# A change to a kernel

A Trainium2 kernel in raw Bass. Each change is traced through the code before it is run; then its result is given, and at the end why.

## The inputs

From the reference program:

~~~python
kernel_name = 'mk_dlrm_tower_d1_rec_r8_1bdcd7'
~~~

The reference program's inputs, by name, type and shape:

~~~text
dense_ctx: float32 [1024, 16]
ids: int32 [1024, 39]
tbl_0: float32 [1250, 16]
tbl_1: float32 [1250, 16]
tbl_2: float32 [12500, 16]
tbl_3: float32 [1000, 16]
tbl_4: float32 [12500, 16]
tbl_5: float32 [1000, 16]
tbl_6: float32 [1000, 16]
tbl_7: float32 [1250, 16]
tbl_8: float32 [1000, 16]
tbl_9: float32 [12500, 16]
tbl_10: float32 [1250, 16]
tbl_11: float32 [1250, 16]
tbl_12: float32 [1000, 16]
tbl_13: float32 [12500, 16]
tbl_14: float32 [1000, 16]
tbl_15: float32 [1000, 16]
tbl_16: float32 [12500, 16]
tbl_17: float32 [1250, 16]
tbl_18: float32 [1000, 16]
tbl_19: float32 [1250, 16]
tbl_20: float32 [12500, 16]
tbl_21: float32 [125000, 16]
tbl_22: float32 [1000, 16]
tbl_23: float32 [12500, 16]
tbl_24: float32 [12500, 16]
tbl_25: float32 [1250, 16]
tbl_26: float32 [12500, 16]
tbl_27: float32 [1250, 16]
tbl_28: float32 [12500, 16]
tbl_29: float32 [125000, 16]
tbl_30: float32 [125000, 16]
tbl_31: float32 [12500, 16]
tbl_32: float32 [125000, 16]
tbl_33: float32 [125000, 16]
tbl_34: float32 [1250, 16]
tbl_35: float32 [12500, 16]
tbl_36: float32 [125000, 16]
tbl_37: float32 [125000, 16]
tbl_38: float32 [12500, 16]
W_top1: float32 [272, 512]
b_top1: float32 [512]
W_top2: float32 [512, 256]
b_top2: float32 [256]
W_top3: float32 [256, 1]
L0_rec_w0: float32 [39, 39, 128]
L0_rec_w1: float32 [39, 64, 128]
L0_rec_w2: float32 [39, 64, 128]
L0_rec_b0: float32 [128]
L0_rec_b1: float32 [128]
L0_rec_b2: float32 [128]
~~~

## The kernel

This version passes the check below.

~~~python
import concourse.bass as bass
from concourse import mybir
from contextlib import ExitStack
BATCH, FIELDS, DIM = 1024, 39, 16
LAYER = 128
NEXT = LAYER // 2
BLOCK = 64
BLOCKS = BATCH // BLOCK
COLS = BLOCK * DIM
BANK = 512
PAIRS = (FIELDS + 1) // 2
SHIFTS = FIELDS // 2 + 1
PER = 3
T0 = -(-SHIFTS // PER)
T1 = -(-FIELDS * NEXT // 128)
ROWS0 = PER * FIELDS
LAST0 = (SHIFTS - PER * (T0 - 1)) * FIELDS
REPEATS = 5
SROWS = REPEATS * FIELDS
STEP = 2 * T1 + T0
REST = T1 - T0
SHIFT = [11 * t % FIELDS for t in range(T1)]
TWIN = T1 - 1
assert sorted((SHIFT[t] + 25 * half) % FIELDS for t in range(T1) for half in range(2)) == sorted([0] + [*range(FIELDS)])
TOP1, TOP2 = 512, 256
TILES1, TILES2 = TOP1 // 128, TOP2 // 128
HALVES = BATCH // BANK
AT_ONCE = 128 // DIM
GROUPS = -(-PAIRS // AT_ONCE)
KINDS = ["GFFGFFF", "GFFGF" * 2 + "GFHGF" + "GFFGF", "GFFGF" + "GFFGF" + "GFHGF" + "GFFGF"]
SHORT = 12
TILES = [list(range(T0)),
         list(range(T0)) + list(range(T0, T0 + 5)) + [TWIN] + list(range(T0 + 5, TWIN)),
         list(range(T0, T1)) + list(range(T0))]
assert all(ts[SHORT] == TWIN for ts in TILES[1:])
assert all(k.count("H") == 1 and k[SHORT] == "H" for k in KINDS[1:])
SPLITS = [[t for t, k in enumerate(ks) if k != "F"] for ks in KINDS]
FULLS = [[t for t, k in enumerate(ks) if k == "F"] for ks in KINDS]
SPLIT_AT = [0, len(SPLITS[0]), len(SPLITS[0]) + len(SPLITS[1])]
FULL_AT = [0, len(FULLS[0]), len(FULLS[0]) + len(FULLS[1])]
N_SPLIT = sum(map(len, SPLITS))
N_FULL = sum(map(len, FULLS))
PRODS, PARTS = 6, 4
ORDER = [(1, t) for t in range(T1)] + [(0, t) for t in range(T0)] + [(2, t) for t in range(T1)]
L1, L0, L2 = 0, T1, T1 + T0
KIND = [KINDS[l][t] for l, t in ORDER]
def rows(l, t):
    if l == 0:
        return ROWS0 if t < T0 - 1 else LAST0
    return 128
def field_at(l, t, p):
    shift = SHIFT[TILES[l][t]]
    if l and TILES[l][t] == TWIN:
        p = p % NEXT
    return (p + shift) % FIELDS
def tile_slot(parity, tile):
    return parity * T0 + tile if tile < T0 else T0 + tile
PROLOGUE = -1
LAST = BLOCKS - 1
def is_step(n, m):
    return isinstance(n, int) and n == m
def executed(n):
    js = range(L0, L2) if is_step(n, PROLOGUE) else range(STEP)
    return [j for j in js if not (is_step(n, LAST) and L0 <= j < L2)]
def reached(n, j, kinds):
    of_step = sum(k in kinds for k in KIND)
    if is_step(n, PROLOGUE):
        return sum(KIND[i] in kinds for i in range(L0, j + 1))
    prologue = sum(k in kinds for k in KINDS[0])
    if j < 0:
        return n * of_step + prologue - sum(k in kinds for k in KIND[STEP + j + 1:])
    return n * of_step + prologue + sum(KIND[i] in kinds for i in executed(n) if i <= j)
def earlier(n, j):
    return [i for i in reversed(executed(n)) if i < j] + list(range(-1, -STEP - 1, -1))
def product_slot(j):
    return j % PRODS
def product_before(n, j):
    return next(i for i in earlier(n, j) if product_slot(i % STEP) == product_slot(j))
def part_slot(j):
    return sum(k != "F" for k in KIND[:j]) % PARTS
def parts_before(n, j):
    return next(i for i in earlier(n, j) if KIND[i] != "F" and part_slot(i % STEP) == part_slot(j))
def build(nc, ids, base, table, w0, w0t, w1, w2, b0, b1, b2, dense, wt1, bt1, wt2, bt2, wt3, out):
    f32, f32r, i32 = mybir.dt.float32, mybir.dt.float32r, mybir.dt.int32
    ALU = mybir.AluOpType
    ACT = mybir.ActivationFunctionType
    AX = mybir.AxisListType
    x0_rows = nc.dram_tensor("x0_rows", [BLOCKS, SROWS, COLS], f32, kind="Internal").ap()
    with ExitStack() as ctx:
        def sb(name, shape, dt=f32):
            return ctx.enter_context(nc.sbuf_tensor(name, shape, dt))
        def ps(name):
            return ctx.enter_context(nc.psum_tensor(name, [128, COLS], f32))
        def sem(name):
            return ctx.enter_context(nc.semaphore(name))
        rows_idx = sb("rows_idx", [128, BLOCKS * PAIRS], i32)
        base_sb = sb("base_sb", [128, BLOCKS * PAIRS], i32)
        block_idx = [sb(f"block_idx{p}", [128, PAIRS], i32) for p in range(2)]
        emb = [sb(f"emb{p}", [128, PAIRS * DIM]) for p in range(2)]
        ident = sb("ident", [128, 128])
        x0T = sb("x0T", [128, GROUPS, 128])
        stack_at = nc.sbuf_base
        x0_stack = sb("x0_stack", [128, COLS])
        SLOTS = 2 * T0 + REST
        x0_tiles = sb("x0_tiles", [128, SLOTS, COLS])
        prod_at = nc.sbuf_base
        prod = sb("prod", [128, PRODS, COLS])
        lo = nc.alloc_sbuf_tensor_at("lo", [128, PRODS, COLS], f32r, offset=prod_at)
        hi = sb("hi", [128, PARTS, COLS], f32r)
        direct01 = sb("direct01", [128, COLS])
        direct2 = sb("direct2", [128, COLS])
        logit01 = sb("logit01", [128, BLOCK + BATCH])
        logit2 = sb("logit2", [128, BLOCK + BATCH])
        wfull = sb("wfull", [128, N_FULL, LAYER])
        whi = sb("whi", [128, N_SPLIT, LAYER], f32r)
        wlo = sb("wlo", [128, N_SPLIT, LAYER], f32r)
        bias = sb("bias", [LAYER, 3])
        wt3_sb = sb("wt3_sb", [128, TOP2 // 128])
        bt1_sb = sb("bt1_sb", [128, TOP1 // 128])
        bt2_sb = sb("bt2_sb", [128, TOP2 // 128])
        acc = [ps("acc0"), ps("acc1")]
        xk = [ps("xk0"), ps("xk1")]
        STAGED = -(-(N_SPLIT + len(FULLS[0]) + T0) * LAYER // COLS)
        stage = x0_tiles[:, SLOTS - STAGED:SLOTS, :].rearrange("p t c -> p (t c)").rearrange("p (w s) -> p w s", s=LAYER)
        w_stage = stage[:, 0:N_SPLIT, :]
        w0f_stage = stage[:, N_SPLIT:N_SPLIT + len(FULLS[0]), :]
        w0t_stage = stage[:, N_SPLIT + len(FULLS[0]):N_SPLIT + len(FULLS[0]) + T0, :]
        pairs_r = nc.alloc_sbuf_tensor_at("pairs_r", [128, 1 + SLOTS, COLS], f32r, offset=stack_at)
        tiles_r = pairs_r[:, 1:, :]
        wt1_sb = x0_tiles[:, 0, :].rearrange("p (t n) -> p t n", n=TOP1)
        wt2_sb = x0_tiles[:, 1, :].rearrange("p (t n) -> p t n", n=TOP2)
        dense_sb = x0_tiles[0:DIM, 2, 0:BATCH]
        wt1d_sb = x0_tiles[0:DIM, 3, 0:TOP1]
        wt1_hi, wt1_lo = (pairs_r[:, p, :].rearrange("p (t n) -> p t n", n=TOP1) for p in (5, 6))
        wt2_hi, wt2_lo = (pairs_r[:, p, :].rearrange("p (t n) -> p t n", n=TOP2) for p in (7, 0))
        own = tile_slot(LAST % 2, 0)
        logits_r = [pairs_r[:, 1:3, :], tiles_r[:, own + 4:own + 6, :]]
        top1, top1_hi, top1_lo = ([place[:, 2 * T0 + 6 * c + p:2 * T0 + 6 * c + p + 2, :]
                                   .rearrange("p t (m s) -> p (t m) s", s=BANK) for c in range(HALVES)]
                                  for place, p in ((x0_tiles, 0), (tiles_r, 2), (tiles_r, 4)))
        top2 = x0_tiles[:, own:own + TILES2, :]
        y_sb = x0_tiles[0:1, own + 3, :]
        ids_loaded = sem("ids_loaded")
        idx_added = sem("idx_added")
        idx_ready = sem("idx_ready")
        rows_gathered = [sem(f"rows_gathered{p}") for p in range(2)]
        ident_zero = sem("ident_zero")
        ident_ready = sem("ident_ready")
        rows_transposed = sem("rows_transposed")
        rows_copied = sem("rows_copied")
        rows_written = sem("rows_written")
        rows_repeated = sem("rows_repeated")
        stack_loaded = sem("stack_loaded")
        tile_loaded = [sem(f"tile_loaded{q}") for q in range(SLOTS)]
        w0_loaded = sem("w0_loaded")
        w0_cleared = sem("w0_cleared")
        w0_summed = sem("w0_summed")
        w12_loaded = sem("w12_loaded")
        whi_ready = sem("whi_ready")
        wlo_ready = sem("wlo_ready")
        top_loaded = sem("top_loaded")
        bias_loaded = sem("bias_loaded")
        product_ready = sem("product_ready")
        hi_ready = sem("hi_ready")
        lo_ready_d = sem("lo_ready_d")
        lo_ready_g = sem("lo_ready_g")
        tile_used = sem("tile_used")
        xk_ready = [sem(f"xk{p}_ready") for p in range(2)]
        z_evacuated = [sem(f"z{l}_evacuated") for l in range(3)]
        direct2_cleared = sem("direct2_cleared")
        direct01_summed = sem("direct01_summed")
        direct2_summed = sem("direct2_summed")
        top_rounded = sem("top_rounded")
        top_split = sem("top_split")
        logits_rounded = sem("logits_rounded")
        logits_split = [sem(f"logits{c}_split") for c in range(HALVES)]
        top1_done = sem("top1_done")
        top1_rounded = sem("top1_rounded")
        top1_split = [sem(f"top1{c}_split") for c in range(HALVES)]
        top2_done = sem("top2_done")
        top2_ready = sem("top2_ready")
        y_done = sem("y_done")
        y_ready = sem("y_ready")
        y_stored = sem("y_stored")
        block = ctx.enter_context(nc.Block())
        def each_step(eng, step):
            with eng.Fori(0, BLOCKS // 2 - 1) as g:
                step(2 * g, 0)
                step(2 * g + 1, 1)
            step(LAST - 1, 0)
            step(LAST, 1)
        def top_bank(layer, c, m):
            bank = lambda z, i: z[:, i * BANK:(i + 1) * BANK]
            free, busy = accumulator(0, LAST % 2), accumulator(1, LAST % 2)
            if layer == 3:
                return bank(busy, c)
            places = ((free, xk[0]), (busy, xk[1])) if layer == 1 else ((free,), (xk[0],))
            return bank(places[c][m // 2], m % 2)
        def past_end(n, ahead):
            return isinstance(n, int) and n + ahead > LAST
        def accumulator(l, parity):
            return acc[1 - parity if l == 0 else parity]
        @block.sync
        def _(sp):
            def load_weights():
                n = len(SPLITS[0])
                sp.dma_start(w_stage[0:ROWS0, 0:n, :], w0[:, 0:n, :]).then_inc(w0_loaded, 16)
                sp.dma_start(w0f_stage[0:ROWS0, 0:len(FULLS[0]) - 1, :], w0[:, n:T0 - 1, :]).then_inc(w0_loaded, 16)
                sp.dma_start(w0f_stage[0:LAST0, len(FULLS[0]) - 1, :], w0[0:LAST0, T0 - 1, :]).then_inc(w0_loaded, 16)
                sp.dma_start(w0t_stage[0:ROWS0, 1:T0 - 1, :], w0t[:, 1:T0 - 1, :]).then_inc(w0_loaded, 16)
                sp.dma_start(w0t_stage[0:LAST0, T0 - 1, :], w0t[0:LAST0, T0 - 1, :]).then_inc(w0_loaded, 16)
                sp.wait_ge(w0_cleared, 1)
                sp.dma_start(w0t_stage[FIELDS:ROWS0, 0, :], w0t[FIELDS:ROWS0, 0, :]).then_inc(w0_loaded, 16)
                for l, b in enumerate((b0, b1, b2)):
                    sp.dma_start(bias[:, l:l + 1], b).then_inc(bias_loaded, 16)
                for l, w in ((1, w1), (2, w2)):
                    n, f = len(SPLITS[l]), len(FULLS[l])
                    sp.dma_start(w_stage[:, SPLIT_AT[l]:SPLIT_AT[l] + n, :],
                                 w[0:n * 128, :].rearrange("(t p) s -> p t s", p=128)).then_inc(w12_loaded, 16)
                    sp.dma_start(wfull[:, FULL_AT[l]:FULL_AT[l] + f, :],
                                 w[n * 128:, :].rearrange("(t p) s -> p t s", p=128)
                                 ).then_inc(w12_loaded, 16)
            def load_top():
                sp.dma_start(wt1_sb[0:NEXT, 0, :], wt1[NEXT:2 * NEXT, :]).then_inc(top_loaded, 16)
                sp.dma_start(wt1_sb[NEXT:128, 0, :], wt1[0:NEXT, :]).then_inc(top_loaded, 16)
                sp.dma_start(wt1_sb[:, 1, :], wt1[128:256, :]).then_inc(top_loaded, 16)
                sp.dma_start(wt1d_sb, wt1[256:256 + DIM, :]).then_inc(top_loaded, 16)
                sp.dma_start(wt2_sb, wt2.rearrange("(t p) n -> p t n", p=128)).then_inc(top_loaded, 16)
                sp.dma_start(wt3_sb[:, :], wt3).then_inc(top_loaded, 16)
                sp.dma_start(bt1_sb[:, :], bt1).then_inc(top_loaded, 16)
                sp.dma_start(bt2_sb[:, :], bt2).then_inc(top_loaded, 16)
                sp.dma_start(dense_sb, dense).then_inc(top_loaded, 16)
            def rows_ap(m, row, dims):
                return bass.AP(x0_rows.tensor, (m * SROWS + row) * COLS, dims)
            def write_rows(m):
                sp.wait_ge(rows_copied, m + 1)
                sp.nop(nofuse=True)
                for g in range(GROUPS):
                    first = g * AT_ONCE
                    for half in range(2):
                        fields = min(AT_ONCE, (PAIRS, FIELDS - PAIRS)[half] - first)
                        sp.dma_start(rows_ap(m, half * PAIRS + first, [[BLOCK, fields * DIM], [1, BLOCK]]),
                                     x0T[0:fields * DIM, g, half * BLOCK:(half + 1) * BLOCK]
                                     ).then_inc(rows_written, 16)
            def repeat_rows(m):
                sp.wait_ge(rows_written, 6 * 16 * (m + 1))
                sp.nop(nofuse=True)
                sp.dma_start(rows_ap(m, FIELDS, [[COLS, FIELDS], [FIELDS * COLS, REPEATS - 1], [1, COLS]]),
                             rows_ap(m, 0, [[COLS, FIELDS], [0, REPEATS - 1], [1, COLS]])
                             ).then_inc(rows_repeated, 16)
            def load_stack(m):
                sp.wait_ge(rows_repeated, 16 * (m + 1))
                sp.nop(nofuse=True)
                for g in range(PER):
                    sp.dma_start(x0_stack[g * FIELDS:(g + 1) * FIELDS, :], rows_ap(m, g, [[COLS, FIELDS], [1, COLS]])
                                 ).then_inc(stack_loaded, 16)
            def load_tile(m, parity, tile):
                slot = tile_slot(parity, tile)
                if tile == TWIN:
                    for half in range(2):
                        sp.dma_start(x0_tiles[half * NEXT:(half + 1) * NEXT, slot, :],
                                     rows_ap(m, SHIFT[tile], [[COLS, NEXT], [1, COLS]])
                                     ).then_inc(tile_loaded[slot], 16)
                else:
                    sp.dma_start(x0_tiles[:, slot, :], rows_ap(m, SHIFT[tile], [[COLS, 128], [1, COLS]])
                                 ).then_inc(tile_loaded[slot], 16)
            sp.dma_start(rows_idx[:, :], ids).then_inc(ids_loaded, 16)
            sp.dma_start(base_sb[:, :], base).then_inc(ids_loaded, 16)
            load_weights()
            write_rows(0)
            repeat_rows(0)
            load_stack(0)
            for tile in range(T1):
                if tile_slot(0, tile) == SLOTS - STAGED:
                    sp.wait_ge(wlo_ready, 3)
                load_tile(0, 0, tile)
            write_rows(1)
            repeat_rows(1)
            sp.wait_ge(product_ready, T0)
            load_stack(1)
            for tile in range(T0):
                load_tile(1, 1, tile)
            def step(n, parity):
                if not past_end(n, 2):
                    write_rows(n + 2)
                if not past_end(n, 1):
                    for t in range(REST):
                        sp.wait_ge(product_ready, reached(n, L2 + t, "FDGH"))
                        sp.nop(nofuse=True)
                        load_tile(n + 1, 1 - parity, TILES[2][t])
                        if t == 0 and not past_end(n, 2):
                            repeat_rows(n + 2)
                            load_stack(n + 2)
                if not past_end(n, 2):
                    for t in range(REST, T1):
                        sp.wait_ge(product_ready, reached(n, L2 + t, "FDGH"))
                        sp.nop(nofuse=True)
                        load_tile(n + 2, parity, TILES[2][t])
                elif not past_end(n, 1):
                    sp.wait_ge(product_ready, reached(n, STEP - 1, "FDGH"))
                    load_top()
            each_step(sp, step)
            sp.wait_ge(y_ready, 2)
            sp.dma_start(out.rearrange("b o -> o b"), y_sb).then_inc(y_stored, 16)
            sp.wait_ge(y_stored, 16)
        @block.gpsimd
        def _(pool):
            def take_indices(m, parity, reuse=True):
                if reuse:
                    pool.wait_ge(rows_gathered[parity], 8 * PAIRS * (m - parity))
                pool.nop(nofuse=True)
                nc.gpsimd.tensor_copy(block_idx[parity][:, :], rows_idx[:, bass.ds(m * PAIRS, PAIRS)]
                                      ).then_inc(idx_ready, 1)
                pool.wait_ge(idx_ready, m + 1)
                if reuse:
                    pool.wait_ge(rows_transposed, m - 1)
                pool.nop(nofuse=True)
            def gather(parity, start, stop):
                for i in range(start, stop):
                    pool.indirect_dma_start(
                        out=emb[parity][:, i * DIM:(i + 1) * DIM], out_offset=None, in_=table,
                        in_offset=bass.IndirectOffsetOnAxis(ap=block_idx[parity][:, i:i + 1], axis=0),
                    ).then_inc(rows_gathered[parity], 16)
            def subtract(n, j):
                r = rows(*ORDER[j])
                pool.wait_ge(hi_ready, reached(n, j, "DGH"))
                nc.gpsimd.tensor_tensor(lo[0:r, product_slot(j), :], prod[0:r, product_slot(j), :],
                                        hi[0:r, part_slot(j), :].bitcast(f32), ALU.subtract).then_inc(lo_ready_g, 1)
            nc.gpsimd.memset(ident[:, :], 0.0).then_inc(ident_zero, 1)
            pool.wait_ge(ids_loaded, 32)
            nc.gpsimd.tensor_tensor(rows_idx[:, :], rows_idx[:, :], base_sb[:, :], ALU.add).then_inc(idx_added, 1)
            pool.wait_ge(idx_added, 1)
            take_indices(0, 0, reuse=False)
            gather(0, 0, PAIRS)
            pool.wait_ge(ident_zero, 1)
            nc.gpsimd.affine_select(out=ident[:, :], in_=ident[:, :], compare_op=ALU.not_equal, fill=1.0, base=0,
                                    pattern=[[-1, 128]], channel_multiplier=1).then_inc(ident_ready, 1)
            take_indices(1, 1, reuse=False)
            gather(1, 0, 14)
            def split_top():
                for i, (w, w_hi, w_lo) in enumerate(((wt1_sb, wt1_hi, wt1_lo), (wt2_sb, wt2_hi, wt2_lo))):
                    pool.wait_ge(top_rounded, i + 1)
                    nc.gpsimd.tensor_tensor(w_lo, w, w_hi.bitcast(f32), ALU.subtract).then_inc(top_split, 1)
            def split_logits():
                for i, logit in enumerate((logit01, logit2)):
                    pool.wait_ge(logits_rounded, i + 1)
                    nc.gpsimd.tensor_tensor(logits_r[0][:, i, BANK:], logit[:, BLOCK:BLOCK + BANK],
                                            logits_r[0][:, i, 0:BANK].bitcast(f32), ALU.subtract
                                            ).then_inc(logits_split[0], 1)
            def split_top1(first, last):
                for m in range(first, last):
                    pool.wait_ge(top1_rounded, m + 1)
                    nc.gpsimd.tensor_tensor(top1_lo[0][:, m, :], top1[0][:, m, :], top1_hi[0][:, m, :].bitcast(f32),
                                            ALU.subtract).then_inc(top1_split[0], 1)
            def layer(n, l, m=None, parity=0, gathers=(0, 0)):
                at, tiles = (L0, L1, L2)[l], [t for t, k in enumerate(KINDS[l]) if k == "G"]
                start, stop = gathers
                if past_end(n, 1):
                    after = {} if l == 1 else {3: split_top, 8: split_logits, 15: lambda: split_top1(0, 1),
                                               18: lambda: split_top1(1, TILES1)}
                else:
                    after = {}
                between = max(1, len(tiles) - (2 if l == 1 else 0))
                for i, t in enumerate(tiles):
                    subtract(n, at + t)
                    if t in after:
                        after[t]()
                    if m is not None and i < between:
                        gather(parity, start + i * (stop - start) // between,
                               start + (i + 1) * (stop - start) // between)
            GATHERS = {0: (0, 4), 2: (4, 12), 1: (12, PAIRS)}
            layer(PROLOGUE, 0, 1, 1, (14, PAIRS))
            take_indices(2, 0)
            gather(0, 0, 8)
            layer(0, 1, 2, 0, (8, PAIRS))
            def step(n, parity):
                m = None if past_end(n, 3) else n + 3
                if m is not None:
                    take_indices(m, 1 - parity)
                if not past_end(n, 1):
                    layer(n, 0, m, 1 - parity, GATHERS[0])
                layer(n, 2, m, 1 - parity, GATHERS[2])
                if not past_end(n, 1):
                    layer(n + 1, 1, m, 1 - parity, GATHERS[1])
            with pool.Fori(0, (BLOCKS - 3) // 2) as g:
                step(2 * g, 0)
                step(2 * g + 1, 1)
            for n in range((BLOCKS - 3) // 2 * 2, BLOCKS):
                step(n, n % 2)
        @block.scalar
        def _(act):
            def copy_rows(m, source, reuse=True):
                act.wait_ge(rows_transposed, m + 1)
                if reuse:
                    act.wait_ge(rows_written, 6 * 16 * m)
                whole, rest = GROUPS - 1, (PAIRS - (GROUPS - 1) * AT_ONCE) * DIM
                nc.scalar.activation(x0T[:, 0:whole, :], source[:, 0:whole * 128], ACT.Copy)
                nc.scalar.activation(x0T[0:rest, whole, :], source[0:rest, whole * 128:GROUPS * 128],
                                     ACT.Copy).then_inc(rows_copied, 1)
            def relu(dst, src, l, first, last):
                return nc.scalar.activation(dst, src, ACT.Relu, bias=bias[first:last, l:l + 1])
            def evacuate(l, m, z, done, copied=None, reuse=True):
                if copied is not None:
                    act.wait_ge(rows_copied, copied)
                act.wait_ge(tile_used, done)
                if l == 0:
                    relu(xk[0][0:NEXT, :], z[0:NEXT, :], 0, 0, NEXT)
                    relu(xk[0][NEXT:128, :], z[0:NEXT, :], 0, 0, NEXT).then_inc(xk_ready[0], 1)
                    if reuse:
                        act.wait_ge(direct01_summed, m)
                    last = relu(direct01[NEXT:128, :], z[NEXT:128, :], 0, NEXT, 128)
                elif l == 1:
                    relu(xk[1][0:NEXT, :], z[NEXT:128, :], 1, NEXT, 128)
                    relu(xk[1][NEXT:128, :], z[NEXT:128, :], 1, NEXT, 128).then_inc(xk_ready[1], 1)
                    return
                else:
                    act.wait_ge(direct2_summed, m + 1)
                    last = relu(direct2[:, :], z[:, :], 2, 0, 128)
                last.then_inc(z_evacuated[l], 1)
            def evacuate_direct1(z):
                relu(direct01[0:NEXT, :], z[0:NEXT, :], 1, 0, NEXT).then_inc(z_evacuated[1], 1)
            def round_hi(n, start, stop):
                for j in range(start, stop):
                    if KIND[j] != "F":
                        r = rows(*ORDER[j])
                        act.wait_ge(product_ready, reached(n, j, "FDGH"))
                        if not is_step(n, PROLOGUE) or SPLITS[0].index(ORDER[j][1]) >= PARTS:
                            act.wait_ge(tile_used, reached(n, parts_before(n, j), "FDGH"))
                        nc.scalar.activation(hi[0:r, part_slot(j), :], prod[0:r, product_slot(j), :],
                                             ACT.Copy).then_inc(hi_ready, 1)
            def round_top():
                act.wait_ge(top_loaded, 9 * 16)
                nc.scalar.activation(wt1_hi, wt1_sb, ACT.Copy).then_inc(top_rounded, 1)
                nc.scalar.activation(wt2_hi, wt2_sb, ACT.Copy).then_inc(top_rounded, 1)
            def round_logits(c):
                if c == 0:
                    act.wait_ge(top_split, 2)
                samples = slice(BLOCK + c * BANK, BLOCK + (c + 1) * BANK)
                act.wait_ge(direct01_summed, (c + 1) * BANK // BLOCK)
                nc.scalar.activation(logits_r[c][:, 0, 0:BANK], logit01[:, samples], ACT.Copy
                                     ).then_inc(logits_rounded, 1)
                act.wait_ge(direct2_summed, (c + 1) * BANK // BLOCK + 1)
                nc.scalar.activation(logits_r[c][:, 1, 0:BANK], logit2[:, samples], ACT.Copy
                                     ).then_inc(logits_rounded, 1)
            def relu_top1(c, start, stop):
                for m in range(start, stop):
                    act.wait_ge(top1_done, c * TILES1 + m + 1)
                    z = top_bank(1, c, m)
                    nc.scalar.activation(top1[c][:, m, :], z, ACT.Relu, bias=bt1_sb[:, m:m + 1])
                    nc.scalar.activation(top1_hi[c][:, m, :], z, ACT.Relu, bias=bt1_sb[:, m:m + 1]
                                         ).then_inc(top1_rounded, 1)
            def relu_top2(c):
                for m in range(TILES2):
                    act.wait_ge(top2_done, c * TILES2 + m + 1)
                    nc.scalar.activation(top2[:, m, c * BANK:(c + 1) * BANK], top_bank(2, c, m), ACT.Relu,
                                         bias=bt2_sb[:, m:m + 1]).then_inc(top2_ready, 1)
            def copy_y(c):
                act.wait_ge(y_done, c + 1)
                nc.scalar.activation(y_sb[:, c * BANK:(c + 1) * BANK], top_bank(3, c, 0)[0:1, :], ACT.Copy
                                     ).then_inc(y_ready, 1)
            act.sem_inc(z_evacuated[2], 1)
            for l in range(3):
                act.wait_ge((w0_summed, w12_loaded, w12_loaded)[l], (1, 64, 64)[l])
                n, r = len(SPLITS[l]), rows(l, 0)
                nc.scalar.activation(whi[0:r, SPLIT_AT[l]:SPLIT_AT[l] + n, :],
                                     w_stage[0:r, SPLIT_AT[l]:SPLIT_AT[l] + n, :], ACT.Copy).then_inc(whi_ready, 1)
            act.wait_ge(bias_loaded, 48)
            copy_rows(0, xk[0], reuse=False)
            round_hi(PROLOGUE, L0, L2)
            evacuate(0, 0, accumulator(0, 1), T0, copied=1, reuse=False)
            copy_rows(1, xk[1])
            XK1_AFTER, DIRECT1_AFTER, COPY_AFTER = 3, 4, 5
            Z0_AFTER, Z2_AFTER = 5, 4
            TOP_AFTER, TOP1_AFTER = (2, 7), 13
            round_hi(0, L1, L1 + Z2_AFTER)
            def step(n, parity):
                z1, z0, z2 = (accumulator(l, parity) for l in (1, 0, 2))
                if past_end(n, 1):
                    round_hi(n, L1 + Z2_AFTER, L0)
                    evacuate(1, n, z1, reached(n, L0 - 1, "FDGH"))
                    evacuate_direct1(z1)
                    round_hi(n, L2, L2 + TOP_AFTER[0])
                    round_top()
                    round_hi(n, L2 + TOP_AFTER[0], L2 + TOP_AFTER[1])
                    round_logits(0)
                    round_hi(n, L2 + TOP_AFTER[1], L2 + TOP1_AFTER)
                    for m in range(TILES1):
                        relu_top1(0, m, m + 1)
                        round_hi(n, L2 + TOP1_AFTER + 2 * m, min(STEP, L2 + TOP1_AFTER + 2 * m + 2))
                    evacuate(2, n, z2, reached(n, STEP - 1, "FDGH"))
                    return
                round_hi(n, L1 + Z2_AFTER, L0 + XK1_AFTER)
                evacuate(1, n, z1, reached(n, L0 - 1, "FDGH"), copied=2)
                round_hi(n, L0 + XK1_AFTER, L0 + DIRECT1_AFTER)
                evacuate_direct1(z1)
                round_hi(n, L0 + DIRECT1_AFTER, L0 + COPY_AFTER)
                if not past_end(n, 2):
                    copy_rows(n + 2, xk[0])
                round_hi(n, L0 + COPY_AFTER, L2 + Z0_AFTER)
                evacuate(0, n + 1, z0, reached(n, L2 - 1, "FDGH"), copied=None if past_end(n, 2) else n + 3)
                round_hi(n, L2 + Z0_AFTER, STEP)
                round_hi(n + 1, L1, L1 + Z2_AFTER)
                evacuate(2, n, z2, reached(n, STEP - 1, "FDGH"))
            each_step(act, step)
            round_logits(1)
            relu_top2(0)
            relu_top1(1, 0, TILES1)
            copy_y(0)
            relu_top2(1)
            copy_y(1)
        @block.vector
        def _(dve):
            nc.vector.memset(w0t_stage[:, 0, :], 0.0).then_inc(w0_cleared, 1)
            nc.vector.memset(direct2[:, :], 0.0).then_inc(direct2_cleared, 1)
            dve.wait_ge(direct2_cleared, 1)
            dve.wait_ge(w0_loaded, 6 * 16)
            n, f = len(SPLITS[0]), len(FULLS[0])
            nc.vector.tensor_tensor(wfull[0:ROWS0, 0:f - 1, :], w0f_stage[0:ROWS0, 0:f - 1, :],
                                    w0t_stage[0:ROWS0, n:T0 - 1, :], ALU.add)
            nc.vector.tensor_tensor(wfull[0:LAST0, f - 1, :], w0f_stage[0:LAST0, f - 1, :],
                                    w0t_stage[0:LAST0, T0 - 1, :], ALU.add)
            nc.vector.tensor_tensor(w_stage[0:ROWS0, 0:n, :], w_stage[0:ROWS0, 0:n, :],
                                    w0t_stage[0:ROWS0, 0:n, :], ALU.add).then_inc(w0_summed, 1)
            dve.wait_ge(w0_summed, 1)
            for l in range(3):
                dve.wait_ge(whi_ready, l + 1)
                part = slice(SPLIT_AT[l], SPLIT_AT[l] + len(SPLITS[l]))
                r = rows(l, 0)
                nc.vector.tensor_tensor(wlo[0:r, part, :], w_stage[0:r, part, :], whi[0:r, part, :].bitcast(f32),
                                        ALU.subtract).then_inc(wlo_ready, 1)
            def product(n, parity, j):
                l, t = ORDER[j]
                r = rows(l, t)
                if not is_step(n, PROLOGUE) or j - L0 >= PRODS:
                    dve.wait_ge(tile_used, reached(n, product_before(n, j), "FDGH"))
                tile = x0_tiles[0:r, tile_slot(1 - parity if l == 0 else parity, TILES[l][t]), :]
                in0, in1 = (x0_stack[0:r, :], tile) if l == 0 else (tile, xk[l - 1][0:r, :])
                nc.vector.tensor_tensor(prod[0:r, product_slot(j), :], in0, in1, ALU.mult).then_inc(product_ready, 1)
            def subtract(n, j):
                r = rows(*ORDER[j])
                dve.wait_ge(hi_ready, reached(n, j, "DGH"))
                if KIND[j] == "H":
                    half = hi[NEXT:128, part_slot(j), :]
                    nc.vector.tensor_tensor(half, prod[NEXT:128, product_slot(j), :], half.bitcast(f32),
                                            ALU.subtract).then_inc(lo_ready_d, 1)
                    return
                nc.vector.tensor_tensor(lo[0:r, product_slot(j), :], prod[0:r, product_slot(j), :],
                                        hi[0:r, part_slot(j), :].bitcast(f32), ALU.subtract).then_inc(lo_ready_d, 1)
            DELAY = 2
            def tiles(n, parity, start, stop):
                for j in range(start, stop):
                    l, t = ORDER[j]
                    if l == 0:
                        if t == 0:
                            dve.wait_ge(stack_loaded, PER * 16 * (n + 2))
                        dve.wait_ge(tile_loaded[tile_slot(1 - parity, TILES[0][t])], 8 * (n + parity) + 16)
                    if l > 0 and t == 0:
                        dve.wait_ge(xk_ready[l - 1], n + 1)
                    if l == 1 and TILES[1][t] >= T0:
                        dve.wait_ge(tile_loaded[tile_slot(parity, TILES[1][t])],
                                    (32 if TILES[1][t] == TWIN else 16) * (n + 1))
                    product(n, parity, j)
                    if j - DELAY >= start and KIND[j - DELAY] in "DH":
                        subtract(n, j - DELAY)
                    if l == 1 and t == T1 // 2:
                        sum_direct2(n)
                    if l == 2 and t == 3:
                        dve.wait_ge(z_evacuated[1], n + 1)
                        sum_direct01(n)
                for j in range(stop - DELAY, stop):
                    if KIND[j] in "DH":
                        subtract(n, j)
            def sum_over_d(dst, src, column):
                return nc.vector.tensor_reduce(dst[:, bass.ds(column, BLOCK)],
                                               src[:, :].rearrange("p (d s) -> p s d", d=DIM), AX.X, ALU.add)
            def sum_direct01(m):
                sum_over_d(logit01, direct01, BLOCK * m + BLOCK).then_inc(direct01_summed, 1)
            def sum_direct2(n):
                dve.wait_ge(z_evacuated[2], n + 1)
                sum_over_d(logit2, direct2, BLOCK * n).then_inc(direct2_summed, 1)
            tiles(PROLOGUE, 1, L0, L2)
            def step(n, parity):
                if past_end(n, 1):
                    tiles(n, parity, L1, L0)
                    tiles(n, parity, L2, STEP)
                else:
                    tiles(n, parity, L1, STEP)
            each_step(dve, step)
            sum_direct2(BLOCKS)
            for i, logit in enumerate((logit01, logit2)):
                dve.wait_ge(logits_rounded, 2 + i + 1)
                nc.vector.tensor_tensor(logits_r[1][:, i, BANK:], logit[:, BLOCK + BANK:BLOCK + BATCH],
                                        logits_r[1][:, i, 0:BANK].bitcast(f32), ALU.subtract
                                        ).then_inc(logits_split[1], 1)
            for m in range(TILES1):
                dve.wait_ge(top1_rounded, TILES1 + m + 1)
                nc.vector.tensor_tensor(top1_lo[1][:, m, :], top1[1][:, m, :], top1_hi[1][:, m, :].bitcast(f32),
                                        ALU.subtract).then_inc(top1_split[1], 1)
        @block.tensor
        def _(pe):
            def transpose_rows(m, parity, target):
                pe.wait_ge(rows_gathered[parity], 8 * PAIRS * (m + 2 - parity))
                pe.nop(nofuse=True)
                for g in range(GROUPS):
                    width = min(128, PAIRS * DIM - g * 128)
                    last = nc.tensor.transpose(target[0:width, g * 128:(g + 1) * 128],
                                               emb[parity][:, g * 128:g * 128 + width], ident[:, :])
                last.then_inc(rows_transposed, 1)
            def contract(n, start, stop, z, between=None):
                columns = [slice(c * BANK, (c + 1) * BANK) for c in range(COLS // BANK)]
                def multiply(j, weights, part, first, last, r=None):
                    r = r or rows(*ORDER[j])
                    for c in columns:
                        for i, w in enumerate(weights):
                            mm = nc.tensor.matmul(z[:, c], w[0:r], part[0:r, c], start=first and i == 0,
                                                  stop=last and i == len(weights) - 1)
                    return mm
                def lo_part(j, tiles):
                    l, t = ORDER[j]
                    w = SPLIT_AT[l] + SPLITS[l].index(t)
                    part = hi[:, part_slot(j), :] if KIND[j] == "H" else lo[:, product_slot(j), :]
                    if KIND[j] in "DH":
                        pe.wait_ge(lo_ready_d, reached(n, j, "DH"))
                    else:
                        pe.wait_ge(lo_ready_g, reached(n, j, "G"))
                    multiply(j, [whi[:, w, :]], part, False, False).then_inc(tile_used, tiles)
                assert KIND[stop - 1] == "F"
                late = None
                for j in range(start, stop):
                    l, t = ORDER[j]
                    if j == stop - 1 and late is not None:
                        lo_part(late, 1)
                        late = None
                    if KIND[j] == "F":
                        w = FULL_AT[l] + FULLS[l].index(t)
                        pe.wait_ge(product_ready, reached(n, j, "FDGH"))
                        mm = multiply(j, [wfull[:, w, :]], prod[:, product_slot(j), :], j == start, j == stop - 1)
                        if late is None:
                            mm.then_inc(tile_used, 1)
                        else:
                            lo_part(late, 2)
                            late = None
                    else:
                        w = SPLIT_AT[l] + SPLITS[l].index(t)
                        pe.wait_ge(hi_ready, reached(n, j, "DGH"))
                        if KIND[j] == "H":
                            multiply(j, [wlo[:, w, :]], hi[:, part_slot(j), :], False, False, r=NEXT)
                        else:
                            multiply(j, [whi[:, w, :], wlo[:, w, :]], hi[:, part_slot(j), :], j == start, False)
                        if late is not None:
                            lo_part(late, 1)
                        late = j
                    if between and between[0] == j:
                        between[1]()
            def top_layer1(c):
                pe.wait_ge(logits_split[c], 2)
                if c == 0:
                    pe.wait_ge(top_split, 2)
                for m in range(TILES1):
                    ms = slice(m * 128, (m + 1) * 128)
                    z = top_bank(1, c, m)
                    nc.tensor.matmul(z, wt1d_sb[:, ms], dense_sb[:, c * BANK:(c + 1) * BANK], start=True, stop=False)
                    for k in range(2):
                        hi_k, lo_k = logits_r[c][:, k, 0:BANK], logits_r[c][:, k, BANK:]
                        nc.tensor.matmul(z, wt1_hi[:, k, ms], hi_k, start=False, stop=False)
                        nc.tensor.matmul(z, wt1_lo[:, k, ms], hi_k, start=False, stop=False)
                        last = nc.tensor.matmul(z, wt1_hi[:, k, ms], lo_k, start=False, stop=k == 1)
                    last.then_inc(top1_done, 1)
            def top_layer2(c):
                for m in range(TILES2):
                    ms = slice(m * 128, (m + 1) * 128)
                    z = top_bank(2, c, m)
                    for k in range(TILES1):
                        if m == 0:
                            pe.wait_ge(top1_split[c], k + 1)
                        nc.tensor.matmul(z, wt2_hi[:, k, ms], top1_hi[c][:, k, :], start=k == 0, stop=False)
                        nc.tensor.matmul(z, wt2_lo[:, k, ms], top1_hi[c][:, k, :], start=False, stop=False)
                        last = nc.tensor.matmul(z, wt2_hi[:, k, ms], top1_lo[c][:, k, :], start=False,
                                                stop=k == TILES1 - 1)
                    last.then_inc(top2_done, 1)
            def top_layer3(c):
                pe.wait_ge(top1_rounded, TILES1 + c + 1)
                for k in range(TILES2):
                    pe.wait_ge(top2_ready, c * TILES2 + k + 1)
                    last = nc.tensor.matmul(top_bank(3, c, 0)[0:1, :], wt3_sb[:, k:k + 1],
                                            top2[:, k, c * BANK:(c + 1) * BANK],
                                            start=(k == 0), stop=(k == TILES2 - 1))
                last.then_inc(y_done, 1)
            pe.wait_ge(ident_ready, 1)
            transpose_rows(0, 0, xk[0])
            pe.wait_ge(wlo_ready, 1)
            contract(PROLOGUE, L0, L2, accumulator(0, 1))
            transpose_rows(1, 1, xk[1])
            pe.wait_ge(wlo_ready, 3)
            def step(n, parity):
                pe.wait_ge(z_evacuated[0], n + 1)
                contract(n, L1, L0, accumulator(1, parity))
                if not past_end(n, 1):
                    pe.wait_ge(z_evacuated[2], n + 1)
                    contract(n, L0, L2, accumulator(0, parity), None if past_end(n, 2) else
                             (L0 + 1, lambda: transpose_rows(n + 2, parity, xk[0])))
                pe.wait_ge(z_evacuated[1], n + 1)
                contract(n, L2, STEP, accumulator(2, parity), (L2 + 10, lambda: top_layer1(0)) if past_end(n, 1) else None)
            each_step(pe, step)
            top_layer2(0)
            top_layer1(1)
            top_layer3(0)
            top_layer2(1)
            top_layer3(1)
def kernel(**inputs):
    import numpy as np
    import concourse.bacc as bacc
    from concourse import mybir as mb
    from concourse.bass_utils import run_bass_kernel_spmd
    def a(name):
        return np.asarray(inputs[name])
    field = (np.arange(2)[:, None] * PAIRS + np.arange(PAIRS)[None, :]) % FIELDS
    ids = a("ids").reshape(BLOCKS, BLOCK, FIELDS)[:, :, field]
    ids = ids.transpose(2, 1, 0, 3).reshape(128, BLOCKS * PAIRS)
    start = np.cumsum([0] + [a(f"tbl_{f}").shape[0] for f in range(FIELDS - 1)]).astype(np.int32)
    base = np.broadcast_to(start[field][:, None, None, :], (2, BLOCK, BLOCKS, PAIRS)).reshape(128, BLOCKS * PAIRS)
    row = np.arange(ROWS0)[:, None]
    h = (row % FIELDS + row // FIELDS) % FIELDS
    k = (row % FIELDS + np.array(SHIFT)[None, SPLITS[0] + FULLS[0]]) % FIELDS
    w0 = a("L0_rec_w0")
    def by_tile(w, l):
        p = np.arange(128)
        return np.concatenate([w[field_at(l, t, p), p % NEXT] for t in SPLITS[l] + FULLS[l]])
    w1 = a("L0_rec_w1")
    b1 = a("L0_rec_b1")
    arrays = {
        "ids": ids,
        "base": base,
        "table": np.concatenate([a(f"tbl_{f}") for f in range(FIELDS)]),
        "w0": w0[h, k],
        "w0t": w0[k, h],
        "w1": by_tile(np.concatenate([w1[:, :, NEXT:], w1[:, :, :NEXT]], axis=2), 1),
        "w2": by_tile(a("L0_rec_w2"), 2),
        "b0": a("L0_rec_b0").reshape(LAYER, 1),
        "b1": np.concatenate([b1[NEXT:], b1[:NEXT]]).reshape(LAYER, 1),
        "b2": a("L0_rec_b2").reshape(LAYER, 1),
        "dense": a("dense_ctx").T,
        "wt1": a("W_top1"),
        "bt1": a("b_top1").reshape(TOP1 // 128, 128).T,
        "wt2": a("W_top2"),
        "bt2": a("b_top2").reshape(TOP2 // 128, 128).T,
        "wt3": a("W_top3").reshape(TOP2 // 128, 128).T,
    }
    arrays = {n: np.ascontiguousarray(v) for n, v in arrays.items()}
    nc = bacc.Bacc("TRN2", target_bir_lowering=False, num_devices=1, dynamic_dma_scratch_size=4096)
    aps = [nc.dram_tensor(n, v.shape, mb.dt.from_np(v.dtype), kind="ExternalInput").ap() for n, v in arrays.items()]
    out = nc.dram_tensor("out", (BATCH, 1), mb.dt.float32, kind="ExternalOutput").ap()
    build(nc, *aps, out)
    r = run_bass_kernel_spmd(nc, [arrays], core_ids=[0])
    return r.results[0]["out"]
~~~

## The check

Each version is built for the chip and then run in the instruction-level simulator with its race detector on. The run must end, and the outputs must be finite and agree with the reference within bounds. A version can fail by a data race, a semaphore race, a deadlock, NaN or inf, wrong values, a read of memory that it has not written, or a refusal by the build. The simulator fills memory that was never written with NaN and refuses most reads of bytes that still belong to an earlier tile.

## Change 1, to the kernel above

~~~diff
--- before.py
+++ after.py
@@ -27,7 +27,7 @@
 HALVES = BATCH // BANK
 AT_ONCE = 128 // DIM
 GROUPS = -(-PAIRS // AT_ONCE)
-KINDS = ["GFFGFFF", "GFFGF" * 2 + "GFHGF" + "GFFGF", "GFFGF" + "GFFGF" + "GFHGF" + "GFFGF"]
+KINDS = ["GFFGFFF", "GFDGF" * 2 + "GFHGF" + "GFDGF", "GFFGF" + "GFFGD" + "GFHGF" + "GFDGF"]
 SHORT = 12
 TILES = [list(range(T0)),
          list(range(T0)) + list(range(T0, T0 + 5)) + [TWIN] + list(range(T0 + 5, TWIN)),
@@ -78,6 +78,7 @@
     return next(i for i in earlier(n, j) if product_slot(i % STEP) == product_slot(j))
 def part_slot(j):
     return sum(k != "F" for k in KIND[:j]) % PARTS
+HELD2 = next(j for j in range(L2, STEP) if KIND[j] in "DH")
 def parts_before(n, j):
     return next(i for i in earlier(n, j) if KIND[i] != "F" and part_slot(i % STEP) == part_slot(j))
 def build(nc, ids, base, table, w0, w0t, w1, w2, b0, b1, b2, dense, wt1, bt1, wt2, bt2, wt3, out):
@@ -200,6 +201,11 @@
             return isinstance(n, int) and n + ahead > LAST
         def accumulator(l, parity):
             return acc[1 - parity if l == 0 else parity]
+        def held(n, parity, j):
+            l = ORDER[j][0]
+            if KIND[j] not in "DH" or l == 2 and past_end(n, 1):
+                return prod[:, product_slot(j), :]
+            return xk[1] if l == 1 else accumulator(0, parity)
         @block.sync
         def _(sp):
             def load_weights():
@@ -419,14 +425,14 @@
                 last.then_inc(z_evacuated[l], 1)
             def evacuate_direct1(z):
                 relu(direct01[0:NEXT, :], z[0:NEXT, :], 1, 0, NEXT).then_inc(z_evacuated[1], 1)
-            def round_hi(n, start, stop):
+            def round_hi(n, parity, start, stop):
                 for j in range(start, stop):
                     if KIND[j] != "F":
                         r = rows(*ORDER[j])
                         act.wait_ge(product_ready, reached(n, j, "FDGH"))
                         if not is_step(n, PROLOGUE) or SPLITS[0].index(ORDER[j][1]) >= PARTS:
                             act.wait_ge(tile_used, reached(n, parts_before(n, j), "FDGH"))
-                        nc.scalar.activation(hi[0:r, part_slot(j), :], prod[0:r, product_slot(j), :],
+                        nc.scalar.activation(hi[0:r, part_slot(j), :], held(n, parity, j)[0:r, :],
                                              ACT.Copy).then_inc(hi_ready, 1)
             def round_top():
                 act.wait_ge(top_loaded, 9 * 16)
@@ -466,40 +472,40 @@
                                      w_stage[0:r, SPLIT_AT[l]:SPLIT_AT[l] + n, :], ACT.Copy).then_inc(whi_ready, 1)
             act.wait_ge(bias_loaded, 48)
             copy_rows(0, xk[0], reuse=False)
-            round_hi(PROLOGUE, L0, L2)
+            round_hi(PROLOGUE, 1, L0, L2)
             evacuate(0, 0, accumulator(0, 1), T0, copied=1, reuse=False)
             copy_rows(1, xk[1])
             XK1_AFTER, DIRECT1_AFTER, COPY_AFTER = 3, 4, 5
             Z0_AFTER, Z2_AFTER = 5, 4
             TOP_AFTER, TOP1_AFTER = (2, 7), 13
-            round_hi(0, L1, L1 + Z2_AFTER)
+            round_hi(0, 0, L1, L1 + Z2_AFTER)
             def step(n, parity):
                 z1, z0, z2 = (accumulator(l, parity) for l in (1, 0, 2))
                 if past_end(n, 1):
-                    round_hi(n, L1 + Z2_AFTER, L0)
+                    round_hi(n, parity, L1 + Z2_AFTER, L0)
                     evacuate(1, n, z1, reached(n, L0 - 1, "FDGH"))
                     evacuate_direct1(z1)
-                    round_hi(n, L2, L2 + TOP_AFTER[0])
+                    round_hi(n, parity, L2, L2 + TOP_AFTER[0])
                     round_top()
-                    round_hi(n, L2 + TOP_AFTER[0], L2 + TOP_AFTER[1])
+                    round_hi(n, parity, L2 + TOP_AFTER[0], L2 + TOP_AFTER[1])
                     round_logits(0)
-                    round_hi(n, L2 + TOP_AFTER[1], L2 + TOP1_AFTER)
+                    round_hi(n, parity, L2 + TOP_AFTER[1], L2 + TOP1_AFTER)
                     for m in range(TILES1):
                         relu_top1(0, m, m + 1)
-                        round_hi(n, L2 + TOP1_AFTER + 2 * m, min(STEP, L2 + TOP1_AFTER + 2 * m + 2))
+                        round_hi(n, parity, L2 + TOP1_AFTER + 2 * m, min(STEP, L2 + TOP1_AFTER + 2 * m + 2))
                     evacuate(2, n, z2, reached(n, STEP - 1, "FDGH"))
                     return
-                round_hi(n, L1 + Z2_AFTER, L0 + XK1_AFTER)
+                round_hi(n, parity, L1 + Z2_AFTER, L0 + XK1_AFTER)
                 evacuate(1, n, z1, reached(n, L0 - 1, "FDGH"), copied=2)
-                round_hi(n, L0 + XK1_AFTER, L0 + DIRECT1_AFTER)
+                round_hi(n, parity, L0 + XK1_AFTER, L0 + DIRECT1_AFTER)
                 evacuate_direct1(z1)
-                round_hi(n, L0 + DIRECT1_AFTER, L0 + COPY_AFTER)
+                round_hi(n, parity, L0 + DIRECT1_AFTER, L0 + COPY_AFTER)
                 if not past_end(n, 2):
                     copy_rows(n + 2, xk[0])
-                round_hi(n, L0 + COPY_AFTER, L2 + Z0_AFTER)
+                round_hi(n, parity, L0 + COPY_AFTER, L2 + Z0_AFTER)
                 evacuate(0, n + 1, z0, reached(n, L2 - 1, "FDGH"), copied=None if past_end(n, 2) else n + 3)
-                round_hi(n, L2 + Z0_AFTER, STEP)
-                round_hi(n + 1, L1, L1 + Z2_AFTER)
+                round_hi(n, parity, L2 + Z0_AFTER, STEP)
+                round_hi(n + 1, 1 - parity, L1, L1 + Z2_AFTER)
                 evacuate(2, n, z2, reached(n, STEP - 1, "FDGH"))
             each_step(act, step)
             round_logits(1)
@@ -535,16 +541,16 @@
                     dve.wait_ge(tile_used, reached(n, product_before(n, j), "FDGH"))
                 tile = x0_tiles[0:r, tile_slot(1 - parity if l == 0 else parity, TILES[l][t]), :]
                 in0, in1 = (x0_stack[0:r, :], tile) if l == 0 else (tile, xk[l - 1][0:r, :])
-                nc.vector.tensor_tensor(prod[0:r, product_slot(j), :], in0, in1, ALU.mult).then_inc(product_ready, 1)
-            def subtract(n, j):
+                nc.vector.tensor_tensor(held(n, parity, j)[0:r, :], in0, in1, ALU.mult).then_inc(product_ready, 1)
+            def subtract(n, parity, j):
                 r = rows(*ORDER[j])
                 dve.wait_ge(hi_ready, reached(n, j, "DGH"))
                 if KIND[j] == "H":
                     half = hi[NEXT:128, part_slot(j), :]
-                    nc.vector.tensor_tensor(half, prod[NEXT:128, product_slot(j), :], half.bitcast(f32),
+                    nc.vector.tensor_tensor(half, held(n, parity, j)[NEXT:128, :], half.bitcast(f32),
                                             ALU.subtract).then_inc(lo_ready_d, 1)
                     return
-                nc.vector.tensor_tensor(lo[0:r, product_slot(j), :], prod[0:r, product_slot(j), :],
+                nc.vector.tensor_tensor(lo[0:r, product_slot(j), :], held(n, parity, j)[0:r, :],
                                         hi[0:r, part_slot(j), :].bitcast(f32), ALU.subtract).then_inc(lo_ready_d, 1)
             DELAY = 2
             def tiles(n, parity, start, stop):
@@ -559,9 +565,11 @@
                     if l == 1 and TILES[1][t] >= T0:
                         dve.wait_ge(tile_loaded[tile_slot(parity, TILES[1][t])],
                                     (32 if TILES[1][t] == TWIN else 16) * (n + 1))
+                    if j == HELD2 and not past_end(n, 1):
+                        dve.wait_ge(z_evacuated[0], n + 2)
                     product(n, parity, j)
                     if j - DELAY >= start and KIND[j - DELAY] in "DH":
-                        subtract(n, j - DELAY)
+                        subtract(n, parity, j - DELAY)
                     if l == 1 and t == T1 // 2:
                         sum_direct2(n)
                     if l == 2 and t == 3:
@@ -569,7 +577,7 @@
                         sum_direct01(n)
                 for j in range(stop - DELAY, stop):
                     if KIND[j] in "DH":
-                        subtract(n, j)
+                        subtract(n, parity, j)
             def sum_over_d(dst, src, column):
                 return nc.vector.tensor_reduce(dst[:, bass.ds(column, BLOCK)],
                                                src[:, :].rearrange("p (d s) -> p s d", d=DIM), AX.X, ALU.add)
~~~

### Trace

1. The diff in order.
- `KINDS` turns l=1 tiles 2, 7, 17 and l=2 tiles 9, 17 into "D". This touches `whi`, `wlo`, `wfull`, `w_stage`, `STAGED` and the `hi` slots.
- `HELD2` is a new index.
- `held` picks `prod`, `xk[1]` or `accumulator(0, parity)` as the home of a D/H product.
- `round_hi` gains `parity` and reads `held`; all its call sites follow.
- `product` writes `held`; `subtract` reads it.
- `tiles` adds a wait on `z_evacuated[0]` at `HELD2`.

2. Numbers. T0=7, T1=20, STEP=47, L1=0, L0=20, L2=27. Splits are 2, 12 and 11, so N_SPLIT=25 (was 20) and N_FULL=5+8+9=22 (was 27). `SHORT`=12 is still "H" in both strings, and each range ends in "F", so the asserts hold. The l=1 D/H positions are j=2, 7, 12, 17; the l=2 ones are j=36, 39, 44, so `HELD2`=36.

3. Does it fit? The growth is 10·512 − 5·512 = 2560 bytes per partition. The whole is about 216.8 KB: tiles 110592, prod 24576, hi 16384, weights 36864, the rest about 28 KB. Against 229376 with the 4096 scratch that the code requests, some 8 KB remain. `STAGED` becomes ceil(37·128/1024)=5, slots 22 to 26. `load_tile` for slot 22 (tile 15) waits `wlo_ready` 3, and by then DVE has read the stage. No space fault.

4. Part slots: 25 splits per step is not a multiple of PARTS=4. Does slot reuse break? j=45 is split number 24, slot 0, and j=0 of the next step is slot 0 too. `parts_before(n, 0)` finds i=-2, and `round_hi` waits on `tile_used` for it; PE's `lo_part(late, 1)` for j=45 comes before j=46 and needs nothing later from ACT. No cycle. For n=0, j=2 is slot 1, i=-7, and the wait is only for 7-6=1, while prologue j=23 also used slot 1. ACT has already passed `evacuate(0, 0, ..., T0)`, which waits `tile_used` 7, so that reuse is closed.

5. Adjacent splits on PE, for example 2D then 3G: `late`=2, then at j=3 the hi multiplies run and `lo_part(2, 1)` follows; j=4 F issues `lo_part(3, 2)`. The counts add to one per tile. `lo_ready_d` is counted over "DH" and `lo_ready_g` over "G", matching the producers in DVE and Pool.

6. One held buffer per layer: is a product overwritten before it is split? Product(2) goes to `xk[1]`; subtract(2) comes after product(4) on DVE and waits `hi_ready` for j=2, so ACT's read is over. Product(7) follows. In l=2, subtract(36) comes after product(38), before product(39). Product(44) is read in the closing loop or at j=46. This holds with DELAY=2.

7. Legality: `xk` and `acc` are fp32 PSUM tensors, and ScalarE reads and VectorE writes of 4-byte data are allowed. The l=2 D product has one PSUM input (`xk[1]`) and a PSUM output; subtract has one PSUM input. The Trainium skill's PSUM page allows at most one PSUM tensor input per VectorE instruction, and that is kept. Pool's G tiles still use `prod`, never PSUM.

8. The l=2 home, `acc[1 - parity]`. Its earlier owner is z0 of block n+1. The last reader is the relu into `direct01`, which increments `z_evacuated[0]`; the new wait asks for n+2, which is initial 1 plus one per step. ACT reaches it after rounding only to j=31, below 36, so there is no deadlock. The next writer is PE `contract(n + 1, L1, ...)` into `acc[1-parity]`. PE has by then waited `lo_ready_d` for j=44, so DVE and ACT reads are complete. In the last step l=2 falls back to `prod`, and the top layers can take their banks there.

9. The l=1 home, `xk[1]`, in a middle step. Before j=2 of step n+1, DVE itself read `xk[1]` last at j=46 of step n, in its own queue. After j=17, ACT's relu into `xk[1]` waits `tile_used` for L0-1, which covers subtract(17). That steady state is ordered. Last step: `top_bank` puts part of layer 1 for c=1 in `xk[1]`, after all the steps, also fine.

10. The first step: who else owns `xk[1]` at start-up? PE runs `transpose_rows(1, 1, xk[1])` after the prologue contraction, writing columns 0 to 383, bank 0. ACT reads them in `copy_rows(1, xk[1])`, issued after `evacuate(0, 0, ...)`. What holds DVE's product(0, 0, 2), which now writes all 1024 columns of `xk[1]`?
- j=0 waits `xk_ready[0]` ≥ 1. That increment is on the second relu of `evacuate(0, 0)`, before ACT's `direct01` relu and before `copy_rows(1, ...)`.
- j=2 waits `tile_used` ≥ `reached(0, -3)` = 7-2 = 5, which the prologue contraction already gave, before the transposes.
- `tile_loaded` in l=1 is waited only for tiles ≥ T0, so not at t=2.
- `sum_direct2` comes at t=10, and subtract(2) comes only later.
No wait on `rows_transposed` 2 or `rows_copied` 2 lies on DVE's path to that write.

11. Could an indirect chain close it? PE's `transpose_rows(1, ...)` depends on `rows_gathered[1]` from Pool; DVE never consumes anything after it before j=2. PE's consumption of j=0 comes after the transposes, but DVE waits for no such `tile_used` value until slot reuse at j=6. ACT's `hi_ready` for j=0 comes after the copy, yet DVE first waits on `hi_ready` in subtract(2), after product(2). So DVE's write is unordered both with PE's transpose writes and with ACT's copy read. If the gathers of block 1 are late, the transposes overwrite the product or the copy picks up products as embeddings. If they are early, the accesses still meet in the same banks, which the PSUM page calls a collision when simultaneous.

12. Weighing: space, operands, slot reuse, the l=2 home and the steady state of `xk[1]` all close. The start-up reuse of `xk[1]` by DVE has no semaphore that orders it with PE's transposes or ACT's copy, on every run, and comes at the first D product. Wrong values would be only a possible consequence. The forecast is a reported data race on `xk1` in step 0.

Verdict before the run: it fails with a data race (chance of passing: 6 in 100).

### Result

The version failed with a data race.

~~~text
PsumBankConflict: PSUM bank conflict (core 0): PE WRITE(xk1) and the earlier DVE WRITE(xk1) both use PSUM bank 6, partitions 0-31, and nothing orders them: the earlier instruction is DVE instruction #18 and engine PE is only synchronized with DVE instructions through #15.
Prior Instruction I-2155 : DVE TensorTensor wait:S[tile_used]>=R[DVE_tmp_2152] out=[dt.float32@xk1_set:[[1024, 128], [1, 1024]]] in=[dt.float32@x0_tiles_set+2048:[[27648, 128], [1, 1024]], dt.float32@xk0_set:[[1024, 128], [1, 1024]]] op=AluOpType.mult  update:S[product_ready]++1
Current Instruction I-2992 :  PE Matmult out=[dt.float32@xk1_set:[[1024, 128], [1, 128]]] in=[dt.float32@ident_set:[[128, 128], [1, 128]], dt.float32@emb1_set:[[320, 128], [1, 128]]] start_tensor_calc=True stop_tensor_calc=True is_transpose=True tile_size=(128, 128) tile_position=(0, 0) 
~~~

## Trying a fix

Step 10 of the trace found this fault: DVE instruction #18, I-2155, is product j=2 of step 0 writing `xk1`, and PE's I-2992 is the first transpose of `transpose_rows(1, 1, xk[1])` into bank 6. DVE needs `rows_copied` at 2 before it.

~~~diff
--- before.py
+++ after.py
@@ -588,4 +588,5 @@
                 sum_over_d(logit2, direct2, BLOCK * n).then_inc(direct2_summed, 1)
             tiles(PROLOGUE, 1, L0, L2)
+            dve.wait_ge(rows_copied, 2)
             def step(n, parity):
                 if past_end(n, 1):
~~~

`rows_copied` reaches 2 only after ACT has waited `rows_transposed` 2 and read `xk[1]`, so one wait orders both PE and ACT. That copy needs only prologue products, gathers and the row writes of block 0, so no cycle appears. All increments come from ACT in order. The remaining risk is that reuse of the held PSUM banks by DVE's own reads and writes rests on queue order, which the first message could have hidden. Chance of passing: 80 in 100.

The patched version failed with a data race.

~~~text
RaceCondition: Single-core race (core 0)
WRITE(xk1) without proper synchronization with prior op READ(xk1) which is DVE instruction #21, but this WRITE is only synchronized with DVE instructions through #18.
Prior Instruction I-2170 : DVE TensorTensor wait:S[hi_ready]>=R[DVE_tmp_2167] out=[dt.float32r@lo_49_set+2048:[[6144, 128], [1, 1024]]] in=[dt.float32@xk1_set:[[1024, 128], [1, 1024]], dt.float32@hi_set+1024:[[4096, 128], [1, 1024]]] op=AluOpType.subtract  update:S[lo_ready_d]++1
Current Instruction I-2185 : DVE TensorTensor wait:S[tile_used]>=R[DVE_tmp_2182] out=[dt.float32@xk1_set:[[1024, 128], [1, 1024]]] in=[dt.float32@x0_tiles_set+14336:[[27648, 128], [1, 1024]], dt.float32@xk0_set:[[1024, 128], [1, 1024]]] op=AluOpType.mult  update:S[product_ready]++1
~~~

### A second try, on top of the first

The first fault is gone, and a second one that it hid now shows. I-2170, DVE instruction #21, is subtract(2) reading `xk1`; I-2185 is product(7) writing it. Products 2, 3 and 4 are #18, #19 and #20. Besides the load of its tile, product(7) waits only for `tile_used` of j=1, so DVE is synchronized through #18 alone. The `held` line gave every l=1 D/H tile one home, and steps 6 and 9 trusted DVE's queue. The same slip stands in l=2, at j=39 and 44, and at j=2 after product(46) of the block before. This repair waits for the last subtraction before each D/H product. `lo_ready_d` serves, `product_ready` would not at j=39: subtract(36) is issued after product(38).

~~~diff
--- before.py
+++ after.py
@@ -568,4 +568,6 @@
                     if j == HELD2 and not past_end(n, 1):
                         dve.wait_ge(z_evacuated[0], n + 2)
+                    if KIND[j] in "DH":
+                        dve.wait_ge(lo_ready_d, reached(n, j - 1, "DH"))
                     product(n, parity, j)
                     if j - DELAY >= start and KIND[j - DELAY] in "DH":
~~~

Each D/H product now waits for the previous D/H subtraction, already issued on DVE, so no cycle arises. At j=2 the count is 7n, zero in block 0, and includes subtract(44), which follows product(46)'s read of `xk1`. At j=39 and 44 it covers subtract(36) and subtract(39). ACT's relu into `xk[1]` waits `tile_used` through L0-1, and PE's reuse of `acc` follows `lo_ready_d`. An unseen race around the last step remains the main risk. Chance of passing: 85 in 100.

The patched version passed the check.

The pass confirms both waits together; neither was proven alone for the whole run, and the patched version was not run on a chip. The patch cures both faults and keeps every new tile. No run shows that a chip would meet the second fault: products 5 and 6 stand between `subtract` for 2 and product(7) in DVE's queue, so the `lo_ready_d` wait may only satisfy the check. Products 0 and 1 can no longer overlap the block 1 copy. The extra wait at j=36, and those in the last block's l=2, are unneeded. "so DVE is synchronized through #18 alone" misplaces the source: #18 is known from the `hi_ready` wait in subtract(2).

## Why change 1 failed

Two rules decide the case. The checker wants two engines' accesses to one PSUM bank and quadrant ordered, as by a wait, and the Trainium skill's PSUM page agrees: two engines in one bank and quadrant at once raise a collision. Before the change products went to `prod`, and the first other writer of `xk[1]`, ACT's `evacuate(1, ...)`, carried `copied=2`. A chip is exposed too: a late transpose overwrites a product, or the copy takes products as embeddings.

The second run adds that the checker does not take DVE's queue order as ordering a write after DVE's own read of the same bytes. A wait or an explicit drain must show that the read has completed. In `prod` that came with slot reuse: `tile_used` for the slot's earlier tile follows PE's use of its low part, which follows the subtraction. The single home in `held` has no such wait.

The trace in hindsight. The forecast of a data race on `xk1` in step 0 was right. Step 10 decided it, and step 11 rightly found no indirect chain.

Step 6 is loose in "Product(44) is read in the closing loop or at j=46": the closing loop covers 45 and 46, so `subtract` for 44 runs only at j=46, after product(46).

Steps 6 and 9 rest on DVE queue order alone ("in its own queue") for overwriting a buffer DVE has just read. The second run refused that for product(7), so "This holds with DELAY=2", "That steady state is ordered" and the matching claim of step 12 do not hold for the check. The patched version adds a `lo_ready_d` wait there. The space, slot and count sums of steps 2 to 5 recount correctly.

To carry over. When a change gives a buffer a new writer on another engine, check the prologue as well as the steady loop: list every start-up use of that buffer (of its whole banks, in PSUM), and find the semaphore that the new writer waits on after each one. Do the same for the writer's own earlier reads: queue order alone did not satisfy the check.
